# A change to a kernel

A Trainium2 kernel in raw Bass. Each change is traced through the code before it is run; then its result is given, and at the end why.

## The inputs

From the reference program:

~~~python
kernel_name = 'mk_decoder_postln_d1_seqx_r4_9c2466'
~~~

The reference program's inputs, by name, type and shape:

~~~text
x: float32 [4, 512, 512]
ctx_1024: float32 [4, 512, 256]
L0_attn_Wq: float32 [512, 512]
L0_attn_bq: float32 [512]
L0_attn_Wk: float32 [512, 512]
L0_attn_bk: float32 [512]
L0_attn_Wv: float32 [512, 512]
L0_attn_bv: float32 [512]
L0_attn_Wo: float32 [512, 512]
L0_attn_bo: float32 [512]
L0_xattn_Wq: float32 [128, 256]
L0_xattn_bq: float32 [128]
L0_xattn_Wk: float32 [128, 256]
L0_xattn_bk: float32 [128]
L0_ffn_w_gate: float32 [2048, 512]
L0_ffn_w_up: float32 [2048, 512]
L0_ffn_w_down: float32 [512, 2048]
~~~

## The kernel

This version passes the check below. Parts that the changes do not touch are left out, as marked.

~~~python
from contextlib import ExitStack
import numpy as np
import concourse.bass as bass
from concourse import mybir
F32 = mybir.dt.float32
F32R = mybir.dt.float32r
ALU = mybir.AluOpType
ACT = mybir.ActivationFunctionType
AX = mybir.AxisListType
P = 128
B, S, E = 4, 512, 512
H, D = 16, 32
CTX, DK = 256, 128
HID = 2048
ST = S // P
KT = E // P
CT = CTX // P
G = H // 4
TILES = 16
PROBS = 4
SLOTS = G * TILES
HT = HID // P
EPS = 1e-5
MASKED = -1e30
LAG = 3
ROW = (3, 2, 0, 1)
SWAP = [i ^ 1 for i in range(32)]
FIRST = TILES + 3
# ... lines 29 to 35 stand in the diff
        return {(kind, g - G): t - SLOTS for (kind, g), t in PLAN.items() if t >= SLOTS and kind != "r"}
    return {(kind, g): t for (kind, g), t in PLAN.items() if turn == "loop" or g < G}
def halves(turn, later):
    keys = [(("q", 1), PLAN["q", G + 1] - SLOTS)] + list(plan("first").items()) + list(plan("loop").items())
    keys = [((kind, g), t + later) for (kind, g), t in keys if kind in "qk" and (turn != "last" or g < G)]
    return [(key, t) for key, t in keys if t in span(turn)]
def span(turn):
    return range(FIRST) if turn == "first" else range(FIRST, FIRST + SLOTS)
class Count:
    def __init__(self, sem, per, base=0):
        self.sem, self.per, self.base = sem, per, base
    def at(self, b, k):
        return b * self.per + (self.base + k)
# ... lines 49 to 65 stand in the diff
    ks = sb("ks", [P, 2, 4, S], F32R)
    raw = sb("raw", [P, 2, S])
    swp = sb("swp", [P, S])
    rot = sb("rot", [P, S])
    qk_hi = sb("qk_hi", [P, 2, S], F32R)
    qk_lo = sb("qk_lo", [P, 2, S], F32R)
    vT = sb("vT", [P, S])
# ... lines 73 to 75 left out
    nmax = sb("nmax", [P, 2, TILES])
    rsum = sb("rsum", [P, 2, ST, 4])
    rrec = sb("rrec", [P, TILES])
    rb = sb("rb", [P, ST, 4, D])
    o = sb("heads", [P, S])
    oT_hi = sb("oT_hi", [P, G, S], F32R)
    oT_lo = sb("oT_lo", [P, G, S], F32R)
# ... lines 83 to 96 stand in the diff
        return res[:].rearrange("p s e -> p (s e)")[:, 0:3 * KT * P if c < G else KT * E]
    pj = ctx.enter_context(nc.psum_tensor("pj", [P, 2, S], F32))
    ps = ctx.enter_context(nc.psum_tensor("ps", [P, 2, S], F32))
    pa = ctx.enter_context(nc.psum_tensor("pa", [P, S], F32))
    pb = ctx.enter_context(nc.psum_tensor("pb", [P, S], F32))
    pc = ctx.enter_context(nc.psum_tensor("pc", [P, S], F32))
    pv = ctx.enter_context(nc.psum_tensor("pv", [P, S], F32))
    scratch = nc.dram_tensor("qk_scratch", (4 * P, S), F32, kind="Internal").ap()
    WEIGHTED = [(0, 0, 1, 6), (0, 1, 1, 8), (1, 1, 1, 9), (0, 2, 2, 0), (1, 2, 2, 2), (2, 2, 2, 4), (3, 3, 1, 7)]
    const_in = sem("const_in")
    sp_passed, dve_passed, pool_passed = (sem(f"{n}_passed") for n in ("sp", "dve", "pool"))
# ... lines 108 to 112 left out
    pj_full = sem("pj_full", len(PLAN), 10)
    pj_moved = sem("pj_moved", len(PLAN), 10)
# ... lines 115 to 131 left out
    ohi_done, olo_done = sem("ohi_done", G), sem("olo_done", G)
    wo_done = sem("wo_done", ST)
    res_in = sem("res_in", 16)
    res_done = sem("res_done", ST)
    z_done = sem("z_done", ST)
    stats_done = sem("stats_done", ST)
    mv_done = sem("mv_done", ST)
# ... lines 139 to 145 stand in the diff
            for turn in ("loop", "last")}
    USES["first"] = USES["loop"]
    def wait_moved(eng, b, turn, kind, g):
        eng.wait_ge(pj_moved.sem, pj_moved.at(b, USES[turn][kind, g] + 1))
    block = ctx.enter_context(nc.Block())
    @block.sync
    def _(sp):
        sp.dma_start(w_stage(0), d["w_qkv"][0:P, :]).then_inc(w_in[0].sem, 16)
        sp.dma_start(x_raw[:], d["xT"][0:P, :]).then_inc(x_in.sem, 16)
        for dst, name in ((bcol, "bcol"), (cos, "cos"), (sin, "sin"), (ident, "ident"), (mask, "mask")):
            sp.dma_start(dst[:], d[name]).then_inc(const_in.sem, 16)
        for g in range(1, G):
            sp.dma_start(w_stage(g), d["w_qkv"][g * P:(g + 1) * P, :]).then_inc(w_in[g].sem, 16)
        sp.dma_start(bo[:], d["bo"]).then_inc(const_in.sem, 16)
# ... lines 160 to 180 left out
        def turn(b, kind):
            stack(b, 2)
            if kind == "loop":
                sp.wait_ge(xhi_done.sem, xhi_done.at(b, 0))
                passed(sp, b, sp_passed)
                sp.wait_ge(xlo_done.sem, xlo_done.at(b, 0))
                passed(sp, b, sp_passed)
                sp.dma_start(x_raw[:], d["xT"][bass.ts(b + 1, P), :]).then_inc(x_in.sem, 16)
            sp.wait_ge(x1_stored.sem, x1_stored.at(b, 0))
            passed(sp, b, sp_passed)
# ... lines 191 to 196 stand in the diff
        sp.sem_inc(x1_stored.sem, 16)
        stack(0, 0)
        sp.wait_ge(w_hi_done.sem, G)
        sp.wait_ge(w_lo_done.sem, G)
        sp.dma_start(w_stage(G), d["wo"]).then_inc(w_in[G].sem, 16)
        stack(0, 1)
        sp.wait_ge(w_hi_done.sem, G + 1)
        sp.wait_ge(w_lo_done.sem, G + 1)
# ... lines 205 to 211 stand in the diff
            n = USES[turn][key]
            if n >= 2 - len(before):
                pe.wait_ge(pj_moved.sem, pj_moved.at(b, n - 1))
            return n % 2
        def close(mm, count):
            mm.then_inc(count.sem, 1)
        def projection(b, turn, kind, g, k):
# ... lines 219 to 226 left out
            bank = USES[turn][kind, g] % 2
            tile = 3 * (g % G) + "qkv".index(kind)
            for part, (w, x) in enumerate(((w_hi, xT_hi), (w_lo, xT_hi), (w_hi, xT_lo))):
                mm = pe.matmul(pj[:, bank, :], w[:, tile, k, :], x[:, k, :],
                               start=(part == 0 and k == 0), stop=(part == 2 and k == KT - 1))
            if k == KT - 1:
                close(mm, pj_full)
        def values(b, turn, g):
            bank = open_pj(b, turn, ("t", g))
            wait_moved(pe, b, turn, "v", g)
            for s in range(ST):
                mm = pe.transpose(pj[:, bank, s * P:(s + 1) * P], vT[:, s * P:(s + 1) * P], ident[:])
            close(mm, pj_full)
        def recips(b, turn, g):
            bank = open_pj(b, turn, ("r", g))
            pe.wait_ge(rb_done.sem, rb_done.at(b, g + 1))
            for s in range(ST):
                mm = pe.transpose(pj[:, bank, s * P:(s + 1) * P], rb[:, s, :, :].rearrange("p r d -> p (r d)"), ident[:])
            close(mm, pj_full)
# ... lines 246 to 254 left out
        def transposes(b, t):
# ... lines 256 to 260 left out
            for k in range(s + 1):
                dst = (pb, pc, pb, pa)[s]
                c = (k if s else 3) * P
                mm = pe.transpose(dst[:, c:c + P], prob[:, t % PROBS, k * P:(k + 1) * P], ident[:])
# ... lines 265 to 292 left out
        def slots(b, turn):
            end = SLOTS if turn == "last" else FIRST + SLOTS
            for t in span(turn):
                if t < end:
                    scores(b, t)
                for (kind, g), first in plan(turn).items():
                    if kind in "qkv" and first <= t < first + 4:
                        projection(b, turn, kind, g, t - first)
                    elif kind == "t" and t == first:
                        values(b, turn, g)
# ... lines 303 to 316 left out
        for kind in "qkv":
            for k in range(KT):
                projection(0, "first", kind, 0, k)
        pe.wait_ge(const_in.sem, 16 * 6)
        values(0, "first", 0)
# ... lines 322 to 326 left out
        with pe.Fori(0, B - 1) as b:
            slots(b, "loop")
        slots(B - 1, "last")
    @block.scalar
    def _(act):
        def w_half(c):
            act.wait_ge(w_in[c].sem, 16)
            dst = w_hi[:, 3 * c:3 * c + 3, :, :] if c < G else wo_hi[:]
            flat = "p a k m -> p (a k m)" if c < G else "p k m -> p (k m)"
            act.copy(dst.rearrange(flat), w_stage(c)).then_inc(w_hi_done.sem, 1)
        def x_half(b, k, first=False):
            if not first and k == 0:
                n = USES["loop"]["v", G - 1]
                act.wait_ge(pj_full.sem, pj_full.at(b, n + 1))
                act.wait_ge(x_in.sem, x_in.at(b, 16))
            act.copy(xT_hi[:, k, :], x_raw[:, k, :]).then_inc(xhi_done.sem, 1)
        def from_pj(b, turn, kind, g):
            n = USES[turn][kind, g]
            act.wait_ge(pj_full.sem, pj_full.at(b, n + 1))
# ... lines 346 to 355 left out
            elif kind == "t":
                if g >= 2:
                    act.wait_ge(av_done.sem, av_done.at(b, g - 1))
                ins = act.copy(vg[:, g % 2, :, :].rearrange("p s m -> p (s m)"), src)
            else:
                if g:
                    act.wait_ge(olo_done.sem, olo_done.at(b, g))
                ins = act.copy(o[:], src)
            ins.then_inc(pj_moved.sem, 1)
        def qk_half(b, u, g):
# ... lines 366 to 369 left out
            act.copy(qk_hi[:, u, :], rot[:]).then_inc(qkhi_done.sem, 1)
# ... lines 371 to 375 left out
                           accum_out=rsum[:, g % 2, s, i // ST:i // ST + 1]).then_inc(exp_done.sem, 1)
        def move_a(b, h):
            if h >= 4:
                act.wait_ge(av_done.sem, av_done.at(b, h // 4))
            act.wait_ge(t_done.sem, t_done.at(b, ST * h + 1))
            act.copy(pT[:, h % 4, 0:8 * P].rearrange("p (k u m) -> p u k m", u=2, m=P)[:, 1, :, :],
                     pa[:].rearrange("p (k m) -> p k m", m=P)).then_inc(a_moved.sem, 1)
# ... lines 383 to 388 stand in the diff
                if t < end:
                    exp(b, t)
                if t % ST == 0 and ST <= t < end + ST:
                    move_a(b, t // ST - 1)
# ... lines 393 to 404 stand in the diff
        act.wait_ge(x_in.sem, 16)
        for k in range(KT):
            x_half(0, k, True)
        act.wait_ge(const_in.sem, 16 * 6)
        for u in range(2):
            from_pj(0, "first", "qk"[u], 0)
        w_half(1)
# ... lines 412 to 419 left out
        with act.Fori(0, B - 1) as b:
            slots(b, "loop")
        slots(B - 1, "last")
    @block.vector
    def _(dve):
        def w_half(c):
            dve.wait_ge(w_hi_done.sem, c + 1)
            hi, lo = (w_hi[:, 3 * c:3 * c + 3, :, :], w_lo[:, 3 * c:3 * c + 3, :, :]) if c < G else (wo_hi[:], wo_lo[:])
            flat = "p a k m -> p (a k m)" if c < G else "p k m -> p (k m)"
            dve.tensor_tensor(lo.rearrange(flat), w_stage(c), hi.rearrange(flat).bitcast(F32),
                              ALU.subtract).then_inc(w_lo_done.sem, 1)
# ... lines 431 to 467 left out
        def x_half(b, k, first=False):
            dve.wait_ge(xhi_done.sem, k + 1 if first else xhi_done.at(b, k + 1))
            dve.tensor_tensor(xT_lo[:, k, :], x_raw[:, k, :], xT_hi[:, k, :].bitcast(F32),
                              ALU.subtract).then_inc(xlo_done.sem, 1)
# ... lines 472 to 476 left out
        def moments(b, s):
            dve.wait_ge(z_done.sem, z_done.at(b, s + 1))
            dve.bn_stats(stats[:, s, :], res[:, s, :]).then_inc(stats_done.sem, 1)
            dve.wait_ge(stats_done.sem, stats_done.at(b, s + 1))
            passed(dve, b, dve_passed)
            dve.bn_aggr(mv[:, s, :], stats[:, s, :]).then_inc(mv_done.sem, 1)
        def layer_norm(b, s):
# ... lines 484 to 489 stand in the diff
                if t < end:
                    row_max(b, t)
                if t % ST == 1 and ST <= t < end + ST:
                    move_b(b, t // ST - 1)
                if t % ST == 2 and ST <= t < end + ST:
# ... lines 495 to 509 stand in the diff
                if t - 2 in OUTPUT:
                    moments(b, OUTPUT[t - 2])
                if t - 4 in OUTPUT:
                    layer_norm(b, OUTPUT[t - 4])
        w_half(0)
        for k in range(KT):
            x_half(0, k, True)
        dve.wait_ge(const_in.sem, 16 * 6)
# ... lines 518 to 522 left out
        with dve.Fori(0, B - 1) as b:
            slots(b, "loop")
        slots(B - 1, "last")
    @block.gpsimd
    def _(pool):
        def x_half(b, k):
            pool.wait_ge(xhi_done.sem, xhi_done.at(b, k + 1))
            pool.tensor_tensor(xT_lo[:, k, :], x_raw[:, k, :], xT_hi[:, k, :].bitcast(F32),
                               ALU.subtract).then_inc(xlo_done.sem, 1)
# ... lines 532 to 540 left out
        def qk_half(b, u, g):
            m = 2 * (g - 1) + u
            pool.wait_ge(qkhi_done.sem, qkhi_done.at(b, m + 1))
            pool.tensor_tensor(qk_lo[:, u, :], rot[:], qk_hi[:, u, :].bitcast(F32),
                               ALU.subtract).then_inc(qklo_done.sem, 1)
        def o_half(b, g):
            pool.wait_ge(ohi_done.sem, ohi_done.at(b, g + 1))
            pool.tensor_tensor(oT_lo[:, g, :], o[:], oT_hi[:, g, :].bitcast(F32),
                               ALU.subtract).then_inc(olo_done.sem, 1)
# ... lines 550 to 552 left out
                pool.tensor_tensor(res[:, s, :], res[:, s, :], bo[:], ALU.add).then_inc(res_done.sem, 1)
        def root(b, s):
            pool.wait_ge(mv_done.sem, mv_done.at(b, s + 1))
            passed(pool, b, pool_passed)
            pool.tensor_scalar(veps[:, s:s + 1], mv[:, s, 1:2], EPS, None, ALU.add).then_inc(veps_done.sem, 1)
            pool.wait_ge(veps_done.sem, veps_done.at(b, s + 1))
            pool.tensor_tensor(rstd[:, s:s + 1], veps[:, s:s + 1], mhalf[:], ALU.pow).then_inc(rstd_done.sem, 1)
        def slots(b, turn):
# ... lines 561 to 570 stand in the diff
                    continue
# ... lines 572 to 578 stand in the diff
        pool.memset(mhalf[:], -0.5).then_inc(half_done.sem, 1)
        pool.wait_ge(const_in.sem, 16 * 6)
        for u in range(2):
            rotate(0, "first", u, 0)
            qk_half(0, u, 0)
        pool.wait_ge(half_done.sem, 1)
        slots(0, "first")
        with pool.Fori(0, B - 1) as b:
            slots(b, "loop")
        slots(B - 1, "last")
NR = 4
BESIDE = {3: [("ctx", 0)], 4: [("qk", 0)], 5: [("e", 0), ("e", 1)], 6: [("e", 2), ("e", 3)],
          7: [("a", 0), ("a", 1)], 8: [("a", 2), ("a", 3)], 9: [("t", 0), ("t", 1)], 10: [("t", 2), ("t", 3)],
          11: [("m", 0)], 12: [("m", 1)], 13: [("m", 2)], 14: [("m", 3)]}
# ... lines 593 to 617 stand in the diff
    att_lo = sb("att_lo", [P, KT, S], F32R)
    emax = sb("emax", [P, KT])
# ... lines 620 to 638 stand in the diff
    pg = ctx.enter_context(nc.psum_tensor("pg", [P, S], F32))
# ... lines 640 to 652 stand in the diff
    emax_done, nemax_done = sem("emax_done", KT, KT), sem("nemax_done", KT, KT)
    e_done = sem("e_done", KT, KT)
    erec_done, att_done = sem("erec_done", KT, KT), sem("att_done", KT, KT)
    a_full = sem("a_full", KT, KT)
    ahi_done, alo_done = sem("ahi_done", KT, KT), sem("alo_done", KT, KT)
# ... lines 658 to 664 stand in the diff
    th_done, half_done3, gated_done = sem("th_done", HT), sem("gate_read", HT), sem("gated_done", HT)
    ghi_done, glo_done = sem("ghi_done", HT), sem("glo_done", HT)
    fin_in = sem("fin_in", 16)
    out_done = sem("out_done", 16, 16)
    z_done = [sem("z2_done", ST, ST), sem("z3_done", ST, 1)]
    stats_done, mv_done, veps_done, rstd_done, ln_done = (
        [sem(f"{n}{k}_done", ST, (ST, 0)[k - 2]) for k in (2, 3)] for n in ("stats", "mv", "veps", "rstd", "ln"))
    block = ctx.enter_context(nc.Block())
    @block.sync
    def _(sp):
        def context(b):
            sp.dma_start(c_raw[:], d["cT"][bass.ts(b + 1, P), :]).then_inc(c_in.sem, 16)
        def features(b):
            sp.dma_start(x[:], x1_dram[bass.ts(b + 1, P), :]).then_inc(x1_in.sem, 16)
        def weights(c):
            sp.dma_start(f_raw[:, c % NR, :], d["w_ffn"][c * P:(c + 1) * P, :]).then_inc(raw_in[c % NR].sem, 16)
        def reload(b, js):
            for j in js:
# ... lines 683 to 685 left out
                weights((j + NR) % HT)
        def slots(b, turn):
            if turn == "loop":
                sp.wait_ge(chi_done.sem, chi_done.at(b, 0))
                passed(sp, b, sp_passed)
                sp.wait_ge(clo_done.sem, clo_done.at(b, 0))
                passed(sp, b, sp_passed)
                context(b)
# ... lines 694 to 696 left out
            sp.dma_start(fin[:], x[:]).then_inc(fin_in.sem, 16)
            sp.wait_ge(fin_in.sem, fin_in.at(b, 16))
            passed(sp, b, sp_passed)
            if turn == "loop":
                sp.wait_ge(t2lo_done.sem, t2lo_done.at(b, 0))
                passed(sp, b, sp_passed)
                features(b)
            reload(b, tiles("loop") if turn == "loop" else range(AHEAD, HT - NR))
            sp.wait_ge(ln_done[1].sem, ln_done[1].at(b, ST))
# ... lines 706 to 718 stand in the diff
        slots(B - 1, "last")
        sp.wait_ge(out_done.sem, out_done.at(B - 1, 16))
    @block.tensor
    def _(pe):
        def close(mm, count):
            mm.then_inc(count.sem, 1)
        def three(dst, n, stationary, moving, first=True, final=True):
# ... lines 726 to 730 left out
        def transposed(b, full, s, bank, src=x):
            for k in range(KT):
                mm = pe.transpose(px[:, bank, k * P:(k + 1) * P], src[:, s, k * P:(k + 1) * P], ident[:])
            close(mm, full)
        def beside(b, kind, n):
            if kind == "qk":
                pe.wait_ge(clo_done.sem, clo_done.at(b, 1))
                pe.wait_ge(chi_done.sem, chi_done.at(b, 1))
                for u in range(2):
                    close(three(px[:, u, :], CT, lambda k: (p_hi[:, u, k, :], p_lo[:, u, k, :]),
                                lambda k: (c_hi[:, k, :], c_lo[:, k, :])), qk_full)
# ... lines 742 to 758 left out
            elif kind == "t":
                if n == 0:
                    pe.wait_ge(x1_in.sem, x1_in.at(b, 16))
# ... lines 762 to 785 left out
        def hidden(b, j, u):
            if u == 0:
                pe.wait_ge(guhi_done.sem, guhi_done.at(b, j + 1))
                pe.wait_ge(gulo_done.sem, gulo_done.at(b, j + 1))
                if j % HT == 0:
                    pe.wait_ge(t2hi_done.sem, t2hi_done.at(b, ST * (j // HT)))
                    pe.wait_ge(t2lo_done.sem, t2lo_done.at(b, ST * (j // HT)))
# ... lines 793 to 798 left out
        def down(b, j):
            if j % HT == 0:
                pe.wait_ge(z_done[1].sem, z_done[1].at(b, ST * (j // HT)))
# ... lines 802 to 805 left out
            for s in range(ST):
                cols = slice(s * P, (s + 1) * P)
                mm = three(pd[:, s, :], 1, lambda k: (g_hi[:, j % 2, cols], g_lo[:, j % 2, cols]),
                           lambda k: (dn_hi[:, j % 2, :], dn_lo[:, j % 2, :]), j % HT == 0, j % HT == HT - 1)
            close(mm, d_full)
        def slots(b, turn):
            for j in tiles(turn):
                hidden(b, j, 0)
                hidden(b, j, 1)
                if turn == "loop":
                    for kind, n in BESIDE.get(j, []):
                        beside(b, kind, n)
                    if j == HT - 1:
                        beside(b, "u", 0)
                if j:
# ... lines 821 to 829 stand in the diff
        beside(-1, "u", 0)
        slots(0, "first")
        with pe.Fori(0, B - 1) as b:
            slots(b, "loop")
        slots(B - 1, "last")
    @block.scalar
    def _(act):
        def gu_half(b, j):
            act.wait_ge(raw_in[j % NR].sem, raw_in[j % NR].at(b, 16 * (j // NR + 1)))
            if j >= 2:
                act.wait_ge(u_full.sem, u_full.at(b, j - 1))
            act.copy(gu_hi[:, j % 2, :, :, :].rearrange("p u k m -> p (u k m)"),
                     f_raw[:, j % NR, 0:2 * KT * P]).then_inc(guhi_done.sem, 1)
        def dn_half(b, j):
            if j >= 2:
                act.wait_ge(d_full.sem, d_full.at(b, j - 1))
            act.copy(dn_hi[:, j % 2, :], f_raw[:, j % NR, 2 * KT * P:]).then_inc(dnhi_done.sem, 1)
        def t_half(b, full, done, dst, s):
            act.wait_ge(full.sem, full.at(b, s + 1))
            act.copy(dst[:, :, s * P:(s + 1) * P], px[:, s % 2, :].rearrange("p (k m) -> p k m", m=P)).then_inc(done.sem, 1)
        def beside(b, steps):
            for kind, n in steps:
                if kind == "ctx":
                    act.wait_ge(c_in.sem, c_in.at(b, 16))
                    act.copy(c_hi[:].rearrange("p k s -> p (k s)"), c_raw[:].rearrange("p k s -> p (k s)")).then_inc(chi_done.sem, 1)
                elif kind == "qk":
                    for u in range(2):
                        act.wait_ge(qk_full.sem, qk_full.at(b, u + 1))
                        act.activation(qk[:, u, :], px[:, u, :], ACT.Identity, bias=pbias[:, u:u + 1]).then_inc(qk_moved.sem, 1)
                    for u in range(2):
                        act.wait_ge(qk_moved.sem, qk_moved.at(b, u + 1))
                        act.copy(qk_hi[:, u, :], qk[:, u, :]).then_inc(qkhi_done.sem, 1)
                elif kind == "e":
                    act.wait_ge(nemax_done.sem, nemax_done.at(b, n + 1))
                    act.activation(e[:, n, :], px[:, n % 2, :], ACT.Exp, bias=nemax[:, n:n + 1], scale=1.0,
                                   accum_out=esum[:, n:n + 1]).then_inc(e_done.sem, 1)
                elif kind == "a":
                    t_half(b, a_full, ahi_done, att_hi, n)
                elif kind == "t":
                    t_half(b, t1_full, t1hi_done, x1T_hi, n)
# ... lines 870 to 872 left out
        def slots(b, turn):
            for j in tiles(turn):
# ... lines 875 to 878 left out
                more = turn != "last" or j < HT - 1
                if more:
                    gu_half(b, j + 1)
                if j == HT - 1 and turn == "loop":
                    transposed(b)
                act.wait_ge(gated_done.sem, gated_done.at(b, j + 1))
                if j >= 2:
                    act.wait_ge(d_full.sem, d_full.at(b, j - 1))
                act.copy(g_hi[:, j % 2, :], gated[:]).then_inc(ghi_done.sem, 1)
                if turn == "loop":
                    beside(b, BESIDE.get(j, []))
# ... lines 890 to 902 stand in the diff
            slots(b, "loop")
        slots(B - 1, "last")
    @block.vector
    def _(dve):
        def gu_half(b, j):
            dve.wait_ge(guhi_done.sem, guhi_done.at(b, j + 1))
            if j >= 2:
                dve.wait_ge(u_full.sem, u_full.at(b, j - 1))
            flat = "p u k m -> p (u k m)"
            dve.tensor_tensor(gu_lo[:, j % 2, :, :, :].rearrange(flat), f_raw[:, j % NR, 0:2 * KT * P],
                              gu_hi[:, j % 2, :, :, :].rearrange(flat).bitcast(F32), ALU.subtract).then_inc(gulo_done.sem, 1)
        def dn_half(b, j):
            dve.wait_ge(dnhi_done.sem, dnhi_done.at(b, j + 1))
            if j >= 2:
                dve.wait_ge(d_full.sem, d_full.at(b, j - 1))
            dve.tensor_tensor(dn_lo[:, j % 2, :], f_raw[:, j % NR, 2 * KT * P:], dn_hi[:, j % 2, :].bitcast(F32),
                              ALU.subtract).then_inc(dnlo_done.sem, 1)
        def t_half(b, hi_done, done, hi, lo, s):
            cols = slice(s * P, (s + 1) * P)
            dve.wait_ge(hi_done.sem, hi_done.at(b, s + 1))
            dve.tensor_tensor(lo[:, :, cols], px[:, s % 2, :].rearrange("p (k m) -> p k m", m=P),
                              hi[:, :, cols].bitcast(F32), ALU.subtract).then_inc(done.sem, 1)
# ... lines 925 to 936 left out
        def normalized(b, which, dst, s):
            dve.wait_ge(rstd_done[which].sem, rstd_done[which].at(b, s + 1))
            dve.tensor_scalar(dst[:, s, :], dst[:, s, :], mv[which][:, s, 0:1], rstd[which][:, s, :],
                              ALU.subtract, ALU.mult).then_inc(ln_done[which].sem, 1)
        def beside(b, steps):
            for kind, n in steps:
                if kind == "e":
                    dve.wait_ge(e_full.sem, e_full.at(b, n + 1))
                    dve.reduce_max(emax[:, n:n + 1], px[:, n % 2, :], AX.X).then_inc(emax_done.sem, 1)
                    dve.wait_ge(emax_done.sem, emax_done.at(b, n + 1))
                    dve.tensor_scalar(nemax[:, n:n + 1], emax[:, n:n + 1], -1.0, None, ALU.mult).then_inc(nemax_done.sem, 1)
                elif kind == "a":
                    t_half(b, ahi_done, alo_done, att_hi, att_lo, n)
                elif kind == "t":
                    t_half(b, t1hi_done, t1lo_done, x1T_hi, x1T_lo, n)
                elif kind == "m":
                    summed(b, 0, m_full, px[:, n % 2, :], x, n, n + 1)
                    moments(b, 0, x, n)
            for kind, n in steps:
                if kind == "e":
                    dve.wait_ge(e_done.sem, e_done.at(b, n + 1))
                    dve.reciprocal(erec[:, n:n + 1], esum[:, n:n + 1]).then_inc(erec_done.sem, 1)
                    dve.wait_ge(erec_done.sem, erec_done.at(b, n + 1))
                    dve.tensor_scalar(e[:, n, :], e[:, n, :], erec[:, n:n + 1], None, ALU.mult).then_inc(att_done.sem, 1)
        def after(b, steps):
            for kind, n in steps:
# ... lines 963 to 967 left out
        def slots(b, turn):
            for j in tiles(turn):
# ... lines 970 to 973 left out
                more = turn != "last" or j < HT - 1
                if more:
                    gu_half(b, j + 1)
# ... lines 977 to 981 left out
                if j == HT - 1 and turn == "loop":
                    transposed(b)
                if turn == "loop":
                    beside(b, BESIDE.get(j, []))
                if j == HT + 1:
                    for s in range(ST):
                        moments(b, 1, fin, s)
                if more:
                    dn_half(b, j + 1)
                if j == HT:
                    for s in range(ST):
                        summed(b, 1, d_full, pd[:, s, :], fin, s, HT)
                if j == HT + 1:
                    for s in range(ST):
                        normalized(b, 1, fin, s)
                if turn == "loop":
                    after(b, BESIDE.get(j, []))
            if turn == "last":
                for s in range(ST):
                    summed(b, 1, d_full, pd[:, s, :], fin, s, HT)
                    moments(b, 1, fin, s)
# ... lines 1003 to 1012 stand in the diff
            beside(-1, steps)
            after(-1, steps)
        transposed(-1)
        slots(0, "first")
        with dve.Fori(0, B - 1) as b:
            slots(b, "loop")
        slots(B - 1, "last")
    @block.gpsimd
    def _(pool):
        def root(b, which, s):
# ... lines 1023 to 1026 left out
            pool.tensor_tensor(rstd[which][:, s, :], veps[which][:, s, :], mhalf[:], ALU.pow).then_inc(rstd_done[which].sem, 1)
        def beside(b, steps):
            for kind, n in steps:
                if kind == "ctx":
                    pool.wait_ge(chi_done.sem, chi_done.at(b, 1))
                    pool.tensor_tensor(c_lo[:].rearrange("p k s -> p (k s)"), c_raw[:].rearrange("p k s -> p (k s)"),
                                       c_hi[:].rearrange("p k s -> p (k s)").bitcast(F32), ALU.subtract).then_inc(clo_done.sem, 1)
                elif kind == "qk":
                    for u in range(2):
                        pool.wait_ge(qkhi_done.sem, qkhi_done.at(b, u + 1))
                        pool.tensor_tensor(qk_lo[:, u, :], qk[:, u, :], qk_hi[:, u, :].bitcast(F32),
                                           ALU.subtract).then_inc(qklo_done.sem, 1)
                elif kind == "m":
                    root(b, 0, n)
        def slots(b, turn):
            for j in tiles(turn):
# ... lines 1043 to 1045 left out
                pool.tensor_tensor(g_lo[:, j % 2, :], gated[:], g_hi[:, j % 2, :].bitcast(F32),
                                   ALU.subtract).then_inc(glo_done.sem, 1)
                if turn == "loop":
                    beside(b, BESIDE.get(j, []))
                if j == HT + 1:
                    for s in range(ST):
                        root(b, 1, s)
# ... lines 1053 to 1061 stand in the diff
            slots(b, "loop")
        slots(B - 1, "last")
def layouts(a):
    def tiles(w):
        return w.reshape(-1, P, w.shape[1]).transpose(1, 0, 2)
    pos = np.arange(S, dtype=np.float32)
    theta = np.power(np.float32(10000.0), -np.arange(0, D, 2, dtype=np.float32) / D)
    angle = pos[None, :] * np.tile(np.repeat(theta, 2), 4)[:, None]
# ... lines 1070 to 1074 left out
    return {
        "xT": x.reshape(B, S, KT, P).transpose(0, 3, 2, 1).reshape(B * P, KT * S),
        "x": x.reshape(B, ST, P, E).transpose(0, 2, 1, 3).reshape(B * P, ST * E),
        "w_qkv": qkv.transpose(3, 1, 0, 2, 4).reshape(G * P, 3 * KT * P),
        "wo": tiles(a["L0_attn_Wo"]).reshape(P, KT * E),
        "bcol": np.stack([a[f"L0_attn_b{n}"].reshape(G, P) for n in "qkv"]).transpose(2, 1, 0).reshape(P, 3 * G),
        "bo": np.broadcast_to(a["L0_attn_bo"], (P, E)),
        "cos": np.cos(angle), "sin": np.sin(angle) * sign,
        "mask": mask, "ident": np.eye(P, dtype=np.float32),
        "cT": a["ctx_1024"].reshape(B, S, CT, P).transpose(0, 3, 2, 1).reshape(B * P, CT * S),
        "w_ctx": np.stack([tiles(a[f"L0_xattn_W{n}"].T) for n in "qk"]).transpose(1, 0, 2, 3).reshape(P, 2 * CT * DK),
        "bctx": np.stack([a["L0_xattn_bq"], a["L0_xattn_bk"]]).T,
        "w_ffn": np.concatenate(
            [w.reshape(HT, P, KT, P).transpose(0, 3, 2, 1).reshape(HT, P, KT * P)
             for w in (a["L0_ffn_w_gate"], a["L0_ffn_w_up"])] +
            [a["L0_ffn_w_down"].T.reshape(HT, P, E)], axis=2).reshape(HT * P, 2 * KT * P + E),
# ... lines 1091 to 1100 stand in the diff
    nc = bacc.Bacc("TRN2", target_bir_lowering=False, num_devices=1)
    arrays, d = {}, {}
    for name, a in layouts({k: np.asarray(v) for k, v in inputs.items()}).items():
        a = np.ascontiguousarray(a)
        arrays[f"in_{name}"] = a
        d[name] = nc.dram_tensor(f"in_{name}", a.shape, F32, kind="ExternalInput").ap()
    out = nc.dram_tensor("out", (B * P, ST * E), F32, kind="ExternalOutput").ap()
    decoder_layer(nc, d, out)
    got = run_bass_kernel_spmd(nc, [arrays], core_ids=[0]).results[0]["out"]
    return got.reshape(B, P, ST, E).transpose(0, 2, 1, 3).reshape(B, S, E)
~~~

## The check

Each version is built for the chip and then run in the instruction-level simulator with its race detector on. The run must end, and the outputs must be finite and agree with the reference within bounds. A version can fail by a data race, a semaphore race, a deadlock, NaN or inf, wrong values, a read of memory that it has not written, or a refusal by the build. The simulator fills memory that was never written with NaN and refuses most reads of bytes that still belong to an earlier tile. The race detector takes semaphore waits and drains, with what follows from them, as order. Queue order serves between TensorE's matmuls and transposes, except in the row-tile case below; on another engine it does not order a compute instruction's write after an earlier compute instruction's read, whatever the distance. It also counts as data races, when nothing orders them, two engines on one PSUM bank and 32-partition quadrant, reads included; two matmuls from different row tiles of one tiling mode into one bank and quadrant; and two Pool instructions in which different Q7 cores both read or both write the same 16 partitions, the cores being counted from each operand's start partition. A wait on an engine's compute instruction covers its earlier compute instructions. Most reads of SBUF or PSUM bytes last written under another tensor's name are refused, padding included.

## Change 1, to the kernel above

~~~diff
--- before.py
+++ after.py
@@ -29,7 +29,9 @@
 PLAN = {("r", 0): 21, ("v", 2): 22, ("t", 2): 27, ("q", 3): 27, ("k", 3): 31, ("v", 3): 35, ("r", 1): 39,
         ("t", 3): 41, ("q", 4): 44, ("k", 4): 48, ("v", 4): 52, ("r", 2): 56, ("t", 4): 58, ("q", 5): 60,
         ("k", 5): 64, ("r", 3): 68, ("v", 5): 69, ("t", 5): 74, ("q", 6): 75, ("k", 6): 79}
+ROTATE, SPLIT_QK, NORMALIZE, SPLIT_O = 4, 6, 1, 1
 SPLIT_X = (39, 40, 41, 42)
+SPLIT_CONTEXT = 66
 OUTPUT = {71: 0, 73: 1, 75: 2, 77: 3}
 def plan(turn):
     if turn == "first":
@@ -49,17 +51,47 @@
 def passed(eng, b, count):
     if not isinstance(b, int):
         eng.sem_inc(count.sem, 1)
-def attention_phase(nc, ctx, d, x1_dram):
+class Between:
+    def __init__(self, nc, ctx):
+        def sb(name, shape, dt=F32):
+            return ctx.enter_context(nc.sbuf_tensor(name, shape, dt))
+        def sem(name, per=0, base=0):
+            return Count(ctx.enter_context(nc.semaphore(name)), per, base)
+        with ExitStack() as first:
+            self.w_hi, self.w_lo, self.xT_hi = (
+                first.enter_context(nc.sbuf_tensor(name, shape, F32R)) for name, shape in (
+                    ("w_hi", [P, 3 * G, KT, P]), ("w_lo", [P, 3 * G, KT, P]), ("xT_hi", [P, KT, S])))
+        self.f_raw = sb("f_raw", [P, NR, 2 * KT * P + E])
+        self.p_raw, self.c_raw = sb("p_raw", [P, 2, CT, DK]), sb("c_raw", [P, CT, S])
+        self.p_hi, self.p_lo = sb("p_hi", [P, 2, CT, DK], F32R), sb("p_lo", [P, 2, CT, DK], F32R)
+        self.c_hi, self.c_lo = sb("c_hi", [P, CT, S], F32R), sb("c_lo", [P, CT, S], F32R)
+        sb("fill", [P, 3 * G * KT * P - 3 * (2 * CT * DK + CT * S)])
+        self.x = sb("x12", [P, ST, E])
+        self.pbias = sb("pbias", [P, 2])
+        self.ident = sb("ident", [P, P])
+        self.mhalf = sb("mhalf", [P, 1])
+        self.x1_stored = sem("x1_stored", 16, 16)
+        self.p_in, self.p_hi_done, self.p_lo_done = sem("p_in"), sem("p_hi_done"), sem("p_lo_done")
+        self.c_in, self.chi_done, self.clo_done = sem("c_in", 16, 16), sem("chi_done", 1, 1), sem("clo_done", 1, 1)
+        self.x1_in = sem("x1_in", 16, 16)
+        self.raw_in = [sem(f"raw_in{n}", 16 * HT // NR) for n in range(NR)]
+def load_between(sp, d, m, x1_dram):
+    sp.dma_start(m.p_raw[:], d["w_ctx"]).then_inc(m.p_in.sem, 16)
+    sp.dma_start(m.pbias[:], d["bctx"]).then_inc(m.p_in.sem, 16)
+    sp.dma_start(m.c_raw[:], d["cT"][0:P, :]).then_inc(m.c_in.sem, 16)
+    sp.dma_start(m.x[:], x1_dram[0:P, :]).then_inc(m.x1_in.sem, 16)
+    for c in range(NR):
+        sp.dma_start(m.f_raw[:, c, :], d["w_ffn"][c * P:(c + 1) * P, :]).then_inc(m.raw_in[c].sem, 16)
+def attention_phase(nc, ctx, d, x1_dram, m):
     def sb(name, shape, dt=F32):
         return ctx.enter_context(nc.sbuf_tensor(name, shape, dt))
     def sem(name, per=0, base=0):
         return Count(ctx.enter_context(nc.semaphore(name)), per, base)
-    w_hi = sb("w_hi", [P, 3 * G, KT, P], F32R)
-    w_lo = sb("w_lo", [P, 3 * G, KT, P], F32R)
+    w_hi, w_lo = m.w_hi, m.w_lo
     wo_hi = sb("wo_hi", [P, KT, E], F32R)
     wo_lo = sb("wo_lo", [P, KT, E], F32R)
     x_raw = sb("x_raw", [P, KT, S])
-    xT_hi = sb("xT_hi", [P, KT, S], F32R)
+    xT_hi = m.xT_hi
     xT_lo = sb("xT_lo", [P, KT, S], F32R)
     res = sb("res", [P, ST, E])
     qs = sb("qs", [P, 2, 4, S], F32R)
@@ -83,14 +115,13 @@
     cos = sb("cos", [P, S])
     sin = sb("sin", [P, S])
     mask = sb("mask", [P, S])
-    ident = sb("ident", [P, P])
+    ident, mhalf = m.ident, m.mhalf
     bcol = sb("bcol", [P, 3 * G])
     bo = sb("bo", [P, E])
     stats = sb("stats", [P, ST, 6])
     mv = sb("mv", [P, ST, 2])
     rstd = sb("rstd", [P, ST])
     veps = sb("veps", [P, ST])
-    mhalf = sb("mhalf", [P, 1])
     def w_stage(c):
         if c < G - 1:
             return pT[:].rearrange("p h n -> p (h n)")[:, 3 * KT * P * c:3 * KT * P * (c + 1)]
@@ -139,7 +170,7 @@
     rstd_done = sem("rstd_done", ST)
     veps_done = sem("veps_done", ST)
     x1_done = sem("x1_done", ST)
-    x1_stored = sem("x1_stored", 16, 16)
+    x1_stored = m.x1_stored
     half_done = sem("half_done")
     before = [("q", 0), ("k", 0), ("v", 0), ("t", 0), ("q", 1)] + list(plan("first"))
     USES = {turn: {key: n for n, key in enumerate(plan(turn))} | {key: n - len(before) for n, key in enumerate(before)}
@@ -191,6 +222,10 @@
             sp.dma_start(res[:], d["x"][bass.ts(b, P), :]).then_inc(res_in.sem, 16)
             for g in range(3, G + 2 if kind == "loop" else G):
                 stack(b, g)
+            if kind == "last":
+                n = USES["last"]["v", G - 1]
+                sp.wait_ge(pj_full.sem, pj_full.at(b, n + 1))
+                load_between(sp, d, m, x1_dram)
             sp.wait_ge(x1_done.sem, x1_done.at(b, ST))
             passed(sp, b, sp_passed)
             sp.dma_start(x1_dram[bass.ts(b, P), :], res[:]).then_inc(x1_stored.sem, 16)
@@ -205,7 +240,6 @@
         with sp.Fori(0, B - 1) as b:
             turn(b, "loop")
         turn(B - 1, "last")
-        sp.wait_ge(x1_stored.sem, x1_stored.at(B - 1, 16))
     @block.tensor
     def _(pe):
         def open_pj(b, turn, key):
@@ -383,6 +417,11 @@
         def o_half(b, g):
             act.wait_ge(o_done.sem, o_done.at(b, g + 1))
             act.copy(oT_hi[:, g, :], o[:]).then_inc(ohi_done.sem, 1)
+        def split_context():
+            act.wait_ge(m.p_in.sem, 32)
+            act.copy(m.p_hi[:].rearrange("p u k m -> p (u k m)"), m.p_raw[:].rearrange("p u k m -> p (u k m)")).then_inc(m.p_hi_done.sem, 1)
+            act.wait_ge(m.c_in.sem, 16)
+            act.copy(m.c_hi[:].rearrange("p k s -> p (k s)"), m.c_raw[:].rearrange("p k s -> p (k s)")).then_inc(m.chi_done.sem, 1)
         def slots(b, turn):
             end = SLOTS if turn == "last" else FIRST + SLOTS
             for t in span(turn):
@@ -393,12 +432,14 @@
                 for (kind, g), first in plan(turn).items():
                     if t == first + (3 if kind in "qkv" else 0):
                         from_pj(b, turn, kind, g)
-                for (kind, g), first in halves(turn, 6):
+                for (kind, g), first in halves(turn, SPLIT_QK):
                     if t == first:
                         qk_half(b, "qk".index(kind), g)
                 for g in range(G):
-                    if turn != "first" and t == PLAN["r", g] + 1:
+                    if turn != "first" and t == PLAN["r", g] + SPLIT_O:
                         o_half(b, g)
+                if turn == "last" and t == SPLIT_CONTEXT:
+                    split_context()
                 if turn == "loop" and t in SPLIT_X:
                     x_half(b, SPLIT_X.index(t))
         w_half(0)
@@ -484,6 +525,13 @@
             dve.wait_ge(rstd_done.sem, rstd_done.at(b, s + 1))
             dve.tensor_scalar(res[:, s, :], res[:, s, :], mv[:, s, 0:1], rstd[:, s:s + 1],
                               ALU.subtract, ALU.mult).then_inc(x1_done.sem, 1)
+        def split_context():
+            dve.wait_ge(m.p_hi_done.sem, 1)
+            dve.tensor_tensor(m.p_lo[:].rearrange("p u k m -> p (u k m)"), m.p_raw[:].rearrange("p u k m -> p (u k m)"),
+                              m.p_hi[:].rearrange("p u k m -> p (u k m)").bitcast(F32), ALU.subtract).then_inc(m.p_lo_done.sem, 1)
+            dve.wait_ge(m.chi_done.sem, 1)
+            dve.tensor_tensor(m.c_lo[:].rearrange("p k s -> p (k s)"), m.c_raw[:].rearrange("p k s -> p (k s)"),
+                              m.c_hi[:].rearrange("p k s -> p (k s)").bitcast(F32), ALU.subtract).then_inc(m.clo_done.sem, 1)
         def slots(b, turn):
             end = SLOTS if turn == "last" else FIRST + SLOTS
             for t in span(turn):
@@ -495,15 +543,17 @@
                     move_c(b, t // ST - 1)
                 if turn != "first" and t % TILES == 3 and t // TILES <= G:
                     recips(b, t // TILES - 1)
-                for (kind, g), first in halves(turn, 4):
+                for (kind, g), first in halves(turn, ROTATE):
                     if t == first:
                         rotate(b, turn, "qk".index(kind), g)
+                if turn == "last" and t == SPLIT_CONTEXT + 1:
+                    split_context()
                 if turn == "first":
                     continue
                 if turn == "loop" and t - 1 in SPLIT_X[1::2]:
                     x_half(b, SPLIT_X.index(t - 1))
                 for g in range(G):
-                    if t == PLAN["r", g] + 1:
+                    if t == PLAN["r", g] + NORMALIZE:
                         normalize(b, turn, g)
                 if t - 1 in OUTPUT:
                     summed(b, OUTPUT[t - 1])
@@ -561,10 +611,10 @@
             for t in span(turn):
                 if turn != "first" and t - 2 in OUTPUT:
                     root(b, OUTPUT[t - 2])
-                for (kind, g), first in halves(turn, 4):
+                for (kind, g), first in halves(turn, ROTATE):
                     if t == first:
                         rotate(b, turn, "qk".index(kind), g)
-                for (kind, g), first in halves(turn, 6):
+                for (kind, g), first in halves(turn, SPLIT_QK):
                     if t == first:
                         qk_half(b, "qk".index(kind), g)
                 if turn == "first":
@@ -572,7 +622,7 @@
                 if turn == "loop" and t in SPLIT_X[::2]:
                     x_half(b, SPLIT_X.index(t))
                 for g in range(G):
-                    if t == PLAN["r", g] + 1:
+                    if t == PLAN["r", g] + SPLIT_O:
                         o_half(b, g)
                 if t == PLAN["q", G]:
                     residual(b)
@@ -593,25 +643,21 @@
 AHEAD = 2
 def tiles(turn):
     return range(*{"first": (0, AHEAD), "loop": (AHEAD, HT + AHEAD), "last": (AHEAD, HT)}[turn])
-def feed_forward_phase(nc, ctx, d, x1_dram, out):
+def feed_forward_phase(nc, ctx, d, x1_dram, out, m):
     def sb(name, shape, dt=F32):
         return ctx.enter_context(nc.sbuf_tensor(name, shape, dt))
     def sem(name, per=0, base=0):
         return Count(ctx.enter_context(nc.semaphore(name)), per, base)
-    f_raw = sb("f_raw", [P, NR, 2 * KT * P + E])
+    f_raw, p_hi, p_lo, c_raw, c_hi, c_lo, pbias, x = m.f_raw, m.p_hi, m.p_lo, m.c_raw, m.c_hi, m.c_lo, m.pbias, m.x
+    ident, mhalf = m.ident, m.mhalf
+    x1_in, c_in, chi_done, clo_done, raw_in = m.x1_in, m.c_in, m.chi_done, m.clo_done, m.raw_in
     gu_hi = sb("gu_hi", [P, 2, 2, KT, P], F32R)
     gu_lo = sb("gu_lo", [P, 2, 2, KT, P], F32R)
     dn_hi = sb("dn_hi", [P, 2, E], F32R)
     dn_lo = sb("dn_lo", [P, 2, E], F32R)
-    c_raw = sb("c_raw", [P, CT, S])
-    c_hi = sb("c_hi", [P, CT, S], F32R)
-    c_lo = sb("c_lo", [P, CT, S], F32R)
-    p_raw = sb("p_raw", [P, 2, CT, DK])
-    p_hi = sb("p_hi", [P, 2, CT, DK], F32R)
-    p_lo = sb("p_lo", [P, 2, CT, DK], F32R)
-    pbias = sb("pbias", [P, 2])
     qk = sb("cqk", [P, 2, S])
     qk_hi = sb("cqk_hi", [P, 2, S], F32R)
+    fin = sb("fin", [P, ST, E])
     qk_lo = sb("cqk_lo", [P, 2, S], F32R)
     e = sb("e", [P, KT, S])
     att_hi = sb("att_hi", [P, KT, S], F32R)
@@ -620,19 +666,15 @@
     nemax = sb("nemax", [P, KT])
     esum = sb("esum", [P, KT])
     erec = sb("erec", [P, KT])
-    x = sb("x12", [P, ST, E])
     x1T_hi = sb("x1T_hi", [P, KT, S], F32R)
     x1T_lo = sb("x1T_lo", [P, KT, S], F32R)
     x2T_hi = sb("x2T_hi", [P, KT, S], F32R)
     x2T_lo = sb("x2T_lo", [P, KT, S], F32R)
-    fin = sb("fin", [P, ST, E])
     th = sb("th", [P, S])
     half = sb("half", [P, S])
     gated = sb("gated", [P, S])
     g_hi = sb("g_hi", [P, 2, S], F32R)
     g_lo = sb("g_lo", [P, 2, S], F32R)
-    ident = sb("ident2", [P, P])
-    mhalf = sb("mhalf2", [P, 1])
     one = sb("one", [P, 1])
     stats, mv, veps, rstd = ([sb(f"{n}{k}", [P, ST, w]) for k in (2, 3)]
                              for n, w in (("stats", 6), ("mv", 2), ("veps", 1), ("rstd", 1)))
@@ -640,13 +682,7 @@
     pu = ctx.enter_context(nc.psum_tensor("pu", [P, S], F32))
     pd = ctx.enter_context(nc.psum_tensor("pd", [P, ST, E], F32))
     px = ctx.enter_context(nc.psum_tensor("px", [P, 2, S], F32))
-    const_in = sem("const2_in")
     sp_passed, dve_passed, pool_passed = (sem(f"{n}_passed2") for n in ("sp", "dve", "pool"))
-    p_hi_done, p_lo_done = sem("p_hi_done"), sem("p_lo_done")
-    half_done = sem("half2_done")
-    x1_in = sem("x1_in", 16, 16)
-    c_in = sem("c_in", 16, 16)
-    chi_done, clo_done = sem("chi_done", 1, 1), sem("clo_done", 1, 1)
     qk_full, qk_moved = sem("cqk_full", 2, 2), sem("cqk_moved", 2, 2)
     qkhi_done, qklo_done = sem("cqkhi_done", 2, 2), sem("cqklo_done", 2, 2)
     e_full = sem("e_full", KT, KT)
@@ -658,7 +694,6 @@
     t1_full, t1hi_done, t1lo_done = (sem(n, ST, ST) for n in ("t1_full", "t1hi_done", "t1lo_done"))
     t2_full, t2hi_done, t2lo_done = (sem(n, ST, ST) for n in ("t2_full", "t2hi_done", "t2lo_done"))
     m_full = sem("m_full", ST, ST)
-    raw_in = [sem(f"raw_in{n}", 16 * HT // NR) for n in range(NR)]
     guhi_done, gulo_done = sem("guhi_done", HT), sem("gulo_done", HT)
     dnhi_done, dnlo_done = sem("dnhi_done", HT), sem("dnlo_done", HT)
     g_full, u_full, d_full = sem("g_full", HT), sem("u_full", HT), sem("d_full", HT)
@@ -706,13 +741,7 @@
             passed(sp, b, sp_passed)
             sp.dma_start(out[bass.ts(b, P), :], fin[:]).then_inc(out_done.sem, 16)
         sp.sem_inc(out_done.sem, 16)
-        sp.dma_start(p_raw[:], d["w_ctx"]).then_inc(const_in.sem, 16)
-        sp.dma_start(pbias[:], d["bctx"]).then_inc(const_in.sem, 16)
-        sp.dma_start(ident[:], d["ident"]).then_inc(const_in.sem, 16)
-        context(-1)
-        features(-1)
-        for c in range(NR):
-            weights(c)
+        sp.wait_ge(m.x1_stored.sem, m.x1_stored.at(B - 1, 16))
         reload(0, tiles("first"))
         with sp.Fori(0, B - 1) as b:
             slots(b, "loop")
@@ -821,9 +850,8 @@
                     down(b, j - 1)
             if turn == "last":
                 down(b, HT - 1)
-        pe.wait_ge(p_hi_done.sem, 1)
-        pe.wait_ge(p_lo_done.sem, 1)
-        pe.wait_ge(const_in.sem, 48)
+        pe.wait_ge(m.p_hi_done.sem, 1)
+        pe.wait_ge(m.p_lo_done.sem, 1)
         for steps in BESIDE.values():
             for kind, n in steps:
                 beside(-1, kind, n)
@@ -890,13 +918,11 @@
                 if more:
                     dn_half(b, j + 1)
         steps = list(BESIDE.values())
-        act.wait_ge(const_in.sem, 48)
-        act.copy(p_hi[:].rearrange("p u k m -> p (u k m)"), p_raw[:].rearrange("p u k m -> p (u k m)")).then_inc(p_hi_done.sem, 1)
-        beside(-1, steps[0])
-        gu_half(0, 0)
-        dn_half(0, 0)
         for step in steps[1:]:
             beside(-1, step)
+            if step is steps[1]:
+                gu_half(0, 0)
+                dn_half(0, 0)
         transposed(-1)
         slots(0, "first")
         with act.Fori(0, B - 1) as b:
@@ -1003,10 +1029,6 @@
                 for s in range(ST):
                     normalized(b, 1, fin, s)
         dve.memset(one[:], 1.0).then_inc(z_done[1].sem, 1)
-        dve.wait_ge(p_hi_done.sem, 1)
-        flat = "p u k m -> p (u k m)"
-        dve.tensor_tensor(p_lo[:].rearrange(flat), p_raw[:].rearrange(flat), p_hi[:].rearrange(flat).bitcast(F32),
-                          ALU.subtract).then_inc(p_lo_done.sem, 1)
         gu_half(0, 0)
         dn_half(0, 0)
         for steps in BESIDE.values():
@@ -1053,9 +1075,7 @@
             if turn == "last":
                 for s in range(ST):
                     root(b, 1, s)
-        pool.memset(mhalf[:], -0.5).then_inc(half_done.sem, 1)
-        pool.wait_ge(half_done.sem, 1)
-        for steps in BESIDE.values():
+        for steps in list(BESIDE.values())[1:]:
             beside(-1, steps)
         slots(0, "first")
         with pool.Fori(0, B - 1) as b:
@@ -1091,10 +1111,12 @@
     }
 def decoder_layer(nc, d, out):
     x1_dram = nc.dram_tensor("x1_scratch", (B * P, ST * E), F32, kind="Internal").ap()
-    with ExitStack() as ctx:
-        attention_phase(nc, ctx, d, x1_dram)
-    with ExitStack() as ctx:
-        feed_forward_phase(nc, ctx, d, x1_dram, out)
+    with ExitStack() as both:
+        between = Between(nc, both)
+        with ExitStack() as ctx:
+            attention_phase(nc, ctx, d, x1_dram, between)
+        with ExitStack() as ctx:
+            feed_forward_phase(nc, ctx, d, x1_dram, out, between)
 def kernel(**inputs):
     import concourse.bacc as bacc
     from concourse.bass_utils import run_bass_kernel_spmd
~~~

### Trace

1. Hunks in order.
- Constants: `ROTATE, SPLIT_QK, NORMALIZE, SPLIT_O = 4, 6, 1, 1` and `SPLIT_CONTEXT = 66`.
- `Between` allocates `w_hi`, `w_lo`, `xT_hi`, closes them, then allocates `f_raw`, `p_*`, `c_*`, `fill`, `x`, `pbias`, `ident`, `mhalf` and semaphores that live through both phases.
- `load_between`: eight DMAs.
- Attention takes `w_hi`, `w_lo`, `xT_hi`, `ident`, `mhalf`, `x1_stored` from `m`.
- SP's last turn waits on `pj_full`, then loads. The final `x1_stored` wait leaves this block.
- ACT and DVE gain `split_context` at t = 66 and 67. Literal offsets become names.
- Feed-forward takes the shared tensors, moves `fin` up, and drops `ident2`, `mhalf2`, `const_in`, `half_done`.
- SP's preloads become the `x1_stored` wait. PE drops a wait. ACT drops the p and c splits and moves `gu_half(0, 0)` after "qk". DVE drops `p_lo`. Pool drops the memset and the "ctx" step.
- `decoder_layer` nests the stacks.

2. Overlay bytes per partition. `w_hi` is 12·4·128·4 = 24576, `w_lo` the same, `xT_hi` 4·512·4 = 8192. `f_raw` is 4·1536·4 = 24576 and covers exactly `w_hi`. `p_raw`, `p_hi`, `p_lo` are 2048 each and `c_raw`, `c_hi`, `c_lo` 4096 each, 18432 together. `fill` is 6144 − 3·(512+1024) = 1536 floats, 6144 bytes, so the group is 24576 = `w_lo`. `x` is 8192 = `xT_hi`. Hence `pbias`, `ident` and `mhalf` come after byte 57344 and touch no attention operand.

3. Can the loads hit weights still in use? SP waits `pj_full.at(b, n + 1)` with n = USES["last"]["v", 3]. plan("last") runs r0, v2, t2, q3, k3, v3, so n = 5. PLAN has 20 entries, base 10: the target is 3·20+10+6 = 76. Increments: 5 from before and 5 in the first turn make 10, three loop turns make 70, and six more reach v3. The base agrees. The closing matmul of v3 is at t = 38. Later projections q4 and on are filtered by `g < G`, so no later matmul reads `w_hi`, `w_lo` or `xT_hi`. The Trainium skill's TensorE page states that matmuls complete in program order, and a wait on an instruction covers the earlier ones.

4. Other users of those bytes: ACT and DVE/Pool `x_half` run only in "loop", the last at b = 2. In the same loop turn SP itself waits for an older `xlo_done`; the turn-2 halves feed projections whose waits stand in omitted lines 219 to 226. A projection reading `xT_lo` must be after that subtraction if the passing code is race-free, so PE's completion carries the reads of `xT_hi` to SP. DVE's `w_half` reads are covered by SP's `w_lo_done` waits.

5. DRAM read: `x1_dram[0:P, :]` is loaded in turn 3. Earlier in that turn SP waits `x1_stored.at(3, 0)` = 64, the manual 16 plus three stores. Batch 0 has landed, and the later store goes to batch 3's rows. Disjoint.

6. Can this deadlock? SP's load comes before its `x1_done` wait. It needs v3, `stack(b, 3)` and the residual load. ACT waits at t = 66 for `p_in` 32 and `c_in` 16; the `pj_full` count that SP needs is from PE near slot 38. DVE at 67 waits for ACT at 66. LayerNorm needs t ≥ 75 and is not required for the load. span("last") is 19 to 82, so both slots occur, once. The lines of `stack` are left out; its g = 3 work concerns q3/k3, moved well before 66.

7. Ordering of the split writes: `p_hi` and `c_hi` lie over old `w_lo`. ACT is behind `p_in`, which is behind SP's PE wait. DVE's `p_lo` and `c_lo` are behind `p_hi_done` and `chi_done`. F32R outputs, same shapes, partition 0 on all operands. `p_in` is awaited at the full 32 for its two DMAs, so the warning about partial DMA counts in the DMA page is met; `c_in` has one DMA in flight.

8. Counts at b = −1: `clo_done.at(-1, 1)` = −1+1+1 = 1, likewise `chi_done`; `x1_in.at(-1, 16)` = 16. ACT's `steps[1:]` and Pool's `[1:]` both skip only "ctx", so no second increment. In loop b = 0 SP waits `at(0, 0)` = 1, loads context, ACT waits 32, and Pool raises `clo_done` to 2. DVE's increment to 1 is therefore ordered before Pool's. Pool's overwrite of `c_lo` follows `qk_full` through ACT's `qkhi_done`, which Pool consumed at −1.

9. The moved `x1_stored` wait is the delicate one: the last store reads `res` when attention ends. What lies over `res` in feed-forward? Offsets after `Between`: `wo_hi` 0, `wo_lo` 8192, `x_raw` 16384, `xT_lo` 24576, `res` 32768 to 40960. Feed-forward: `gu_hi` 0, `gu_lo` 8192, `dn_hi` 16384, `dn_lo` 20480, `cqk` 24576, `cqk_hi` 28672, `fin` 32768 to 40960. Exactly `fin`. Its first writer is `sp.dma_start(fin[:], x[:])` in the loop, behind SP's `x1_stored.at(3, 16)` = 80 (16 + 4·16). Nothing else writes there sooner.

10. Other phase-boundary reuse: PE no longer has a feed-forward DMA ahead of its first `px` write. Is there an order against attention's PSUM readers? The separation comes from the end of the first `nc.Block()`. In the passing version `dve.memset(one[:])` and Pool's memset already started with no wait of their own, over reclaimed space, which agrees with a block-end barrier but does not prove it. The printed lines do not show the barrier's body.

11. Removed waits and constants: `ident` is the same name and PE waited `const_in` 96 in attention; `mhalf` was memset by Pool, which waited `half_done`. `pbias` is read by ACT, which waited `p_in` 32. `raw_in[0]` reaches 16 for `gu_half(0, 0)`.

12. Reordered ACT start: "qk" waits only for PE, whose inputs are done. DVE starts with `gu_half(0, 0)`, waiting for ACT after "qk"; "qk" needs nothing of DVE, so no cycle. `step is steps[1]` is true once.

13. Space: attention gains `pbias`, 8 bytes (perhaps padded). Visible sizes plus likely sizes for omitted tensors come near 212000 of about 212,800, but those sizes are not all printed; the growth is tiny. Feed-forward sums to about 175000. Eleven more semaphores live in attention; the full number is not shown. Local `m` in Pool's `qk_half` shadows only inside that function.

14. Weighing: no fault has been followed to a failure. The riskiest access is the last store's read of `res` across the boundary, closed by `sp.wait_ge(m.x1_stored.sem, m.x1_stored.at(B - 1, 16))` together with `fin` at the very bytes of `res`. The residue is the unseen block barrier and the tight space. The forecast is a pass.

Verdict before the run: it passes the check (chance of passing: 84 in 100).

### Result

The version passed the check.

## Why change 1 passed

A near version failed with a data race:

~~~text
RaceCondition: Single-core race (core 0)
WRITE(cqk_lo) without proper synchronization with prior op READ(res) that updates x1_stored to 80, but this WRITE only waited on x1_stored >= 64. The prior op is SDMA packets on HWDGE queue of SP (qSPDynamicHW) engines 0,1,2,3,4,5,6,7,8,9,10,11,12,13,14,15 (#222 on engine 0).
Prior Instruction I-352 :  SP DMACopy wait:S[x1_done]>=16 out=[dt.float32@x1_scratch_set+786432:[[2048, 128], [1, 2048]]] in=[dt.float32@res_set:[[2048, 128], [1, 2048]]] queue=qSPDynamicHW mode=Copy oob_is_err=True cce_op=AluOpType.bypass single_packet=False ant_dge_precooked=True  update:S[x1_stored]+=16
[cut]
~~~

From that version to this one:

~~~diff
--- before.py
+++ after.py
@@ -658,4 +658,5 @@
     qk = sb("cqk", [P, 2, S])
     qk_hi = sb("cqk_hi", [P, 2, S], F32R)
+    fin = sb("fin", [P, ST, E])
     qk_lo = sb("cqk_lo", [P, 2, S], F32R)
     e = sb("e", [P, KT, S])
@@ -670,5 +671,4 @@
     x2T_hi = sb("x2T_hi", [P, KT, S], F32R)
     x2T_lo = sb("x2T_lo", [P, KT, S], F32R)
-    fin = sb("fin", [P, ST, E])
     th = sb("th", [P, S])
     half = sb("half", [P, S])
~~~

The place most easily broken is the last `x1_dram` store, which still reads `res` when attention's block ends, because this change moved the `x1_stored` wait out of that block.

Counted from the end of `Between`, `res` lies at bytes 32768 to 40960. With `fin` declared after `qk_hi`, `fin` takes exactly those bytes. The first writer of `fin` is SP's `sp.dma_start(fin[:], x[:])`, issued after `sp.wait_ge(m.x1_stored.sem, m.x1_stored.at(B - 1, 16))`, which is 80.

In the near version `fin` stood after `x2T_lo`, so `cqk_lo` began at 32768. The message names that pair: WRITE(`cqk_lo`) against READ(`res`), ordered only to `x1_stored` >= 64, while the store raises it to 80. By declaration order `e` would lie over the second half of `res` too, a conflict the cut message does not show (likely).

The deciding rule comes from the message: the later write was ordered only to 64. The DMA skill page agrees that only the full completion count shows a DMA is done; a compute engine finishing its block says nothing of SP's DMA.

The early loads go over `w_hi`, `w_lo` and `xT_hi` only, after `pj_full` 76.

On a chip. No chip run of this version is shown, and a pass in the simulator leaves that open.

The trace in hindsight. The forecast was right. Step 9 decided it: it placed `res` and `fin` on the same bytes and named the wait for 80 ahead of the first write.

Step 4, "run only in "loop"", is false: ACT and DVE also call `x_half(0, k, True)` before the slots; those are long done by turn 3. Step 12, "DVE starts with `gu_half(0, 0)`", is false: `dve.memset(one[:], 1.0)` comes first, and adds no wait.

Step 4 rested on left-out projection waits, step 6 on left-out `stack`, step 10 on the unseen barrier, and step 13 guessed attention's total. The pass settles, for the checker, that the build fits and that no race or deadlock arises there.

To carry over. When a completion wait on a DMA store is moved past a block whose memory is then reused, add up the byte offsets and check that each new tensor over the store's source is first written behind the full completion count.
